# A change to a kernel

A Trainium2 kernel in raw Bass. Each change is traced through the code before it is run; then its result is given, and at the end why.

## The inputs

The reference program's inputs, by name, type and shape:

~~~text
L0_attn_x: float32 [2, 2048, 256]
L0_attn_Wq: float32 [256, 256]
L0_attn_bq: float32 [256]
L0_attn_Wk: float32 [256, 256]
L0_attn_bk: float32 [256]
L0_attn_Wv: float32 [256, 256]
L0_attn_bv: float32 [256]
L0_attn_Wo: float32 [256, 256]
L0_attn_bo: float32 [256]
L0_ffn_gamma_x: float32 [256]
L0_ffn_gamma_slot: float32 [256]
L0_ffn_slot_embeds: float32 [8, 128, 256]
L0_ffn_w1: float32 [256, 1024]
L0_ffn_w2: float32 [1024, 256]
L0_c: float32 [2, 256]
L0_wmod: float32 [256, 1536]
L1_attn_ln_gamma: float32 [256]
L1_attn_ln_beta: float32 [256]
L1_attn_W_in: float32 [256, 1160]
L1_attn_b_in: float32 [1160]
L1_attn_A_log: float32 [8]
L1_attn_D_skip: float32 [8]
L1_attn_dt_bias: float32 [8]
L1_attn_W_out: float32 [512, 256]
L1_attn_b_out: float32 [256]
L1_ffn_gate_w: float32 [16, 256]
L1_ffn_Wg: float32 [16, 512, 256]
L1_ffn_Wu: float32 [16, 512, 256]
L1_ffn_Wd: float32 [16, 256, 512]
L1_ffn_Ws_g: float32 [512, 256]
L1_ffn_Ws_u: float32 [512, 256]
L1_ffn_Ws_d: float32 [256, 512]
L1_c: float32 [2, 256]
L1_wmod: float32 [256, 1536]
~~~

## The kernel

This version passes the check below. Parts that the changes do not touch are left out, as marked.

~~~python
import concourse.bass as bass
from concourse import mybir
from contextlib import ExitStack
F32 = mybir.dt.float32
BF16 = mybir.dt.bfloat16
I32 = mybir.dt.int32
ALU = mybir.AluOpType
FR = mybir.dt.float32r
ACT = mybir.ActivationFunctionType
AX = mybir.AxisListType.X
P = 128
B, T, C = 2, 2048, 256
CH = C // P
NTB = T // P
# ... lines 15 to 20 left out
WINDOW = 16
# ... lines 22 to 26 left out
USED = []
def setup(nc, ctx):
    def sb(name, shape, dt=F32):
        return ctx.enter_context(nc.sbuf_tensor(name, shape, dt))
    def ps(name, shape, dt=F32):
        return ctx.enter_context(nc.psum_tensor(name, shape, dt))
    def sem(name):
# ... lines 34 to 43 stand in the diff
    nc.tensor.matmul(out, ah, bh, start=start, stop=False)
    nc.tensor.matmul(out, al, bh, start=False, stop=False)
    return nc.tensor.matmul(out, ah, bl, start=False, stop=stop)
# ... lines 47 to 56 left out
def finish_stats(nc, chain, powed, m, n0, n1, eps=LN_EPS):
# ... lines 58 to 70 left out
    def gpsimd():
        pool.wait_ge(chain, 7)
        pool.tensor_tensor(rstd, rstd, m.neghalf[:, n0:n1], ALU.pow).then_inc(powed, 1)
    return vector, gpsimd
def attention(nc, m, w):
    scale = float(C) ** -0.5
    with ExitStack() as ctx:
        sb, ps, sem = setup(nc, ctx)
# ... lines 79 to 139 left out
        block = ctx.enter_context(nc.Block())
# ... lines 141 to 223 left out
        gate = {0: None, 1: 0, 2: 1}
# ... lines 225 to 227 left out
        def _(sp):
            chunk = lambda v, c: v[:, c * 512:(c + 1) * 512].rearrange("(h p) n -> p h n", p=P)
            xt = w["x"].rearrange("(t p) c -> p t c", p=P)
            sp.dma_start(cc[:], w["c_cols"].rearrange("l p h b -> p l h b")).then_inc(s["c_in"], 16)
            sp.dma_start(wm[0][0], chunk(w["wmod0"], 0)).then_inc(wm_in[0][0], 16)
            sp.dma_start(m.x[:, tile(0):tile(0) + GT, :], xt[:, tile(0):tile(0) + GT, :]).then_inc(x_in[0], 16)
            sp.dma_start(wm[0][1], chunk(w["wmod0"], 1)).then_inc(wm_in[0][1], 16)
            sp.dma_start(m.x[:, tile(1):tile(1) + GT, :], xt[:, tile(1):tile(1) + GT, :]).then_inc(x_in[1], 16)
            sp.dma_start(wm[0][2], chunk(w["wmod0"], 2)).then_inc(wm_in[0][2], 16)
            for c in range(NMOD // 2):
                sp.dma_start(wm[1][c], chunk(w["wmod1"], c)).then_inc(wm_in[1][c], 16)
            for p in range(2, NGR):
                sp.dma_start(m.x[:, tile(p):tile(p) + GT, :], xt[:, tile(p):tile(p) + GT, :]).then_inc(x_in[p], 16)
            sp.dma_start(m.se, w["slot_embeds"].rearrange("(t p) c -> p t c", p=P)).then_inc(s["slots_in"], 16)
            sp.dma_start(gamma[:], w["gamma_slot"].partition_broadcast(P)).then_inc(s["slots_in"], 16)
            sp.wait_ge(s["lo_done"], at["m", len(MODS) - 1, 0] + 1)
            for k in range(NMOD):
                sp.dma_start(m.mod_dram[1][:, k, :], rows[k]).then_inc(s["stored"], 16)
            sp.wait_ge(s["stored"], 16 * NMOD)
            sp.wait_ge(s["gated"], B)
            sp.wait_ge(s["gated_rows"], B)
            sp.dma_start(gx, w["gamma_x"].partition_broadcast(P)).then_inc(s["gx_in"], 16)
            sp.wait_ge(s["x_done"], NT - NTB // 2)
            sp.dma_start(m.x_dram[:, NTB // 2:NTB, :], m.x[:, NT - NTB // 2:NT, :]).then_inc(s["stored"], 16)
            sp.wait_ge(s["stored"], 16 * NMOD + 16)
            sp.wait_ge(s["x_done"], NT)
        @block.gpsimd
        def _(pool):
# ... lines 256 to 259 left out
            nc.gpsimd.affine_select(out=m.ident[:], in_=m.ident[:], compare_op=ALU.not_equal, fill=1.0,
                                    base=0, pattern=[[-1, P]], channel_multiplier=1).then_inc(s["shaped"], 1)
            pool.wait_ge(s["shaped"], 1)
            nc.gpsimd.tensor_copy(m.identb[:], m.ident[:])
            nc.gpsimd.affine_select(out=m.mask[:], in_=m.mask[:], compare_op=ALU.is_ge, fill=NEG,
                                    base=WINDOW - P, pattern=[[1, 2 * P]], channel_multiplier=-1).then_inc(s["shaped"], 1)
# ... lines 266 to 268 left out
                nc.gpsimd.tensor_tensor(m.rstd[:, group], m.rstd[:, group], m.neghalf[:, group], ALU.pow).then_inc(s["powed"], 1)
# ... lines 270 to 305 left out
        def _(pe):
# ... lines 307 to 345 left out
            def turn(job):
                _, p, o = job
# ... lines 348 to 354 left out
            def turn_embeddings(job):
                _, k, half = job
# ... lines 357 to 361 left out
            def query(job):
                _, p, o = job
# ... lines 364 to 369 left out
            def value(job):
                _, p, o = job
# ... lines 372 to 403 left out
            def transposes(job):
                _, n, g = job
# ... lines 406 to 410 left out
            def weighted(job):
                _, n, g = job
# ... lines 413 to 440 left out
        def _(act):
# ... lines 442 to 537 left out
        def _(dve):
# ... lines 539 to 624 left out
            def update(n):
                b, it = ROWS[n]
                t, two = b * NTB + it, slice(n % 2, n % 2 + 1)
                dve.wait_ge(s["exp_done"], n + 1)
                nc.vector.reciprocal(rden[:, two], esum[:, two]).then_inc(s["rden_done"], 1)
                dve.wait_ge(s["rden_done"], n + 1)
                dve.wait_ge(s["rowed"], (own_q(n)[0] + 1) * GT)
                dve.wait_ge(s["pv_done"], probs_to[n + 1])
                nc.vector.scalar_tensor_tensor(out=m.x[:, t, :], in0=pO[:], scalar=rden[:, two], in1=m.x[:, t, :],
                                               op0=ALU.mult, op1=ALU.add).then_inc(s["x_done"], 1)
# ... lines 635 to 639 left out
            def stats(p):
# ... lines 641 to 751 left out
STATE, HEADS = 64, 8
INNER = 2 * C
# ... lines 754 to 760 left out
def soft_mixture(nc, m, w):
    with ExitStack() as ctx:
        sb, ps, sem = setup(nc, ctx)
        KB = 1024
# ... lines 765 to 804 left out
        m.cs = placed("cs", [P, NT, 4, HEADS], kept + 2 * W_BYTES)
        m.upto, cumT, m.after, m.ones = [placed(n, [P, P], kept + 22 * KB + k * KB // 2) for k, n in enumerate(("upto", "cumT", "after", "ones"))]
# ... lines 807 to 815 left out
        f_e, f_u, f_d, f_z, f_l, f_dA, f_cum = [placed("f_" + n, [P, P], area + (20 + 10 * (k // 4)) * KB + k % 4 * KB // 2)
# ... lines 817 to 824 left out
        PAIRS = NTB // 2
# ... lines 826 to 830 left out
        m.last_rows = [uh_[1][:, q % 2] for q in range(PAIRS - 2, PAIRS)]
# ... lines 832 to 844 left out
        names = ("stat_chain stat_powed centred normed squared clamped powed xn_done xT_ready xT_high xT_low "
                 "l_ready part_done max_done nmax_done exp_done raw_done top_done t_ready t_copied_a t_copied_d sl_ready rsum_done sl_scaled e_high "
                 "h_ready h_done y_ready y_done ones_done mt_ready rmax_done tops_kept tops_in shifted p_done o_ready "
                 "crs_done x_done w_in x_out x_back st_done small_in mods_in u_bias u_chain u_pow "
                 "u_cent u_h u_st u_mv u_var u_pow2 u_nb u_un u_add u_gate u_x u_last "
# ... lines 850 to 856 stand in the diff
        NH = NTB // 2
        parts = [("w1", 0), ("w1", 1), ("slots", 0), ("w2", 0), ("w2", 1)] + [("hid", n) for n in range(3)] + [("slots", 1)]
        parts += [("hid", n) for n in range(3, SH * HT)]
# ... lines 860 to 862 left out
        def staged(b, g):
            return (pT[:], upper_half)[g % 2] if b else (pT[:], pO[:], upper_half, pT[:])[g]
# ... lines 865 to 883 left out
        DECAYS = [(0, NTB, (0, "dt", PAIRS - 1, 0)), (NTB, NTB + m.decayed, (1, "dt", m.decayed // 2 - 1, 0))]
        dt_, wdt_, ecum_, cums_ = [m.cs[:, :, k, :] for k in range(4)]
        def decay_cols(k):
            a, z, _ = DECAYS[k]
# ... lines 888 to 903 left out
        def _(sp):
# ... lines 905 to 955 left out
            sp.wait_ge(s["y_ready"], B * E)
# ... lines 957 to 959 left out
            def decay_rows(k):
                sp.wait_ge(s["f_cumT"], k + 1)
                a, z, _ = DECAYS[k]
                sp.dma_start(m.cum_dram[a * HEADS:z * HEADS, :], cumT[0:(z - a) * HEADS, :]).then_inc(s["f_out"], 16)
            def first_stage():
                sp.wait_ge(s["o_ready"], B * NTB)
                sp.wait_ge(s["f_kept"], 1)
                sp.wait_ge(s["f_out"], 16)
                sp.wait_ge(s["f_turned"], 2)
                sp.dma_start(m.csb[:, 0], m.cs[:, 0]).then_inc(s["bb_in"], 16)
# ... lines 970 to 972 left out
            for q in range(PAIRS):
# ... lines 974 to 978 left out
                if q == 1:
                    sp.wait_ge(u_out[0], 16 * (PAIRS // 2 + 1))
# ... lines 981 to 984 left out
            sp.wait_ge(s["bb_in"], 48)
            sp.wait_ge(s["bias_in"], 32)
# ... lines 987 to 994 stand in the diff
                b, q = n // PAIRS, n % PAIRS
                tiles = slice(b * NTB + 2 * q, b * NTB + 2 * q + 2)
                pool.wait_ge(s["u_chain"], 7 * (n + 1))
                nc.gpsimd.tensor_tensor(m.rstd[:, tiles], m.rstd[:, tiles], m.neghalf[:, 0:2], ALU.pow).then_inc(s["u_pow"], 1)
            def state_rows(b):
                power(b * PAIRS)
                for q in range(PAIRS):
                    n = b * PAIRS + q
                    h, xq = rows_of(b, q), m.x[:, b * NTB + 2 * q:b * NTB + 2 * q + 2, :]
                    pool.wait_ge(s["u_var"], n + 1)
                    nc.gpsimd.tensor_tensor(urs[:, q % 2], urs[:, q % 2], m.neghalf[:, 0:2], ALU.pow).then_inc(s["u_pow2"], 1)
                    if q + 1 < PAIRS:
                        power(n + 1)
                    if b and q >= PAIRS - 3:
                        continue
                    pool.wait_ge(s["u_un"], n + 1)
                    nc.gpsimd.tensor_tensor(h, h, over(ubout[b][:], 2), ALU.add).then_inc(s["u_add"], 1)
                    pool.wait_ge(s["u_add"], n + 1)
# ... lines 1013 to 1018 stand in the diff
                    for g in range(NG):
                        pool.wait_ge(s["clamped"], g + 1)
                        nc.gpsimd.tensor_tensor(ss[:, g % 2], ss[:, g % 2], m.neghalf[:, 0:GT], ALU.pow).then_inc(s["powed"], 1)
                    state_rows(0)
                pool.wait_ge(s["h_ready"], (b + 1) * SH * HT)
                for a in range(SH):
                    nc.gpsimd.memset(sp_[a][:].rearrange("p (e c) -> p e c", c=PW)[:, :, C:PW], 1.0).then_inc(s["ones_done"], 1)
            pool.wait_ge(s["sl_ready"], B * E)
            for v in (m.upto, m.after, m.ones):
                nc.gpsimd.memset(v[:], 1.0).then_inc(s["ones_set"], 1)
            pool.wait_ge(s["ones_set"], 3)
            nc.gpsimd.affine_select(out=m.upto[:], in_=m.upto[:], compare_op=ALU.is_ge, fill=0.0,
                                    base=0, pattern=[[1, P]], channel_multiplier=-1).then_inc(s["shaped"], 1)
            nc.gpsimd.affine_select(out=m.after[:], in_=m.after[:], compare_op=ALU.is_gt, fill=0.0,
                                    base=0, pattern=[[-1, P]], channel_multiplier=1).then_inc(s["shaped"], 1)
            pool.wait_ge(s["y_ready"], B * E)
            state_rows(1)
        @block.vector
        def _(dve):
            def modulate(b, g):
                if g >= 2:
                    dve.wait_ge(s["xn_done"], XN_PARTS + (g - 1) * GT)
                else:
                    dve.wait_ge(s["y_ready"], b * E)
# ... lines 1043 to 1145 left out
            def update(b, t):
                n = b * NTB + t + 1
                r, xt = crs[:, t % 2:t % 2 + 1], m.x[:, b * NTB + t, :]
                dve.wait_ge(s["o_ready"], n)
                nc.vector.reciprocal(r, pO[:, t % 2, C:PW]).then_inc(s["crs_done"], 1)
                dve.wait_ge(s["crs_done"], n)
                nc.vector.scalar_tensor_tensor(out=xt, in0=pO[:, t % 2, 0:C], scalar=r, in1=xt,
                                               op0=ALU.mult, op1=ALU.add).then_inc(s["x_done"], 1)
                dve.wait_ge(s["x_done"], n)
                nc.vector.bn_stats(m.st[:, b * NTB + t, :], xt).then_inc(s["st_done"], 1)
# ... lines 1156 to 1227 left out
                nc.vector.tensor_scalar_add(u, e, 1.0).then_inc(s["f_u"], 1)
                dve.wait_ge(s["f_u"], k + 1)
                nc.vector.tensor_scalar_add(d, u, -1.0).then_inc(s["f_chain"], 1)
                dve.wait_ge(s["f_chain"], CHAIN * k + 1)
                nc.vector.tensor_scalar(z, d, 0.0, None, ALU.is_equal).then_inc(s["f_chain"], 1)
                dve.wait_ge(s["f_chain"], CHAIN * k + 2)
                nc.vector.tensor_tensor(d, d, z, ALU.add).then_inc(s["f_chain"], 1)
                dve.wait_ge(s["f_chain"], CHAIN * k + 3)
                nc.vector.reciprocal(d, d).then_inc(s["f_chain"], 1)
                nc.vector.tensor_tensor(z, z, e, ALU.mult).then_inc(s["f_chain"], 1)
                dve.wait_ge(s["f_chain"], CHAIN * k + 4)
                nc.vector.tensor_tensor(d, d, e, ALU.mult).then_inc(s["f_chain"], 1)
# ... lines 1240 to 1244 left out
                nc.vector.tensor_tensor(l, l, d, ALU.mult).then_inc(s["f_chain"], 1)
                dve.wait_ge(s["f_chain"], CHAIN * k + 7)
                dve.wait_ge(s["f_chain"], CHAIN * k + 5)
                nc.vector.tensor_tensor(l, l, z, ALU.add).then_inc(s["f_chain"], 1)
# ... lines 1249 to 1261 left out
                nc.vector.tensor_copy(f_cum[:, cols], decay_bank(k, 0)).then_inc(s["f_kept"], 1)
# ... lines 1263 to 1267 left out
                nc.vector.tensor_copy(cumT[0:rows, :], pL[0:rows, (2 + k) * GW:(2 + k) * GW + P]).then_inc(s["f_cumT"], 1)
# ... lines 1269 to 1430 left out
        def _(act):
# ... lines 1432 to 1615 left out
        def _(pe):
# ... lines 1617 to 1736 left out
                nc.tensor.matmul(decay_bank(k, 2)[0:STATE], m.ones[:, 0:STATE], dA, start=True, stop=True).then_inc(s["f_cum"], 1)
# ... lines 1738 to 1740 left out
                nc.tensor.transpose(pL[0:cols.stop, (2 + k) * GW:(2 + k) * GW + P], f_cum[:, cols], m.ident[:]).then_inc(s["f_turned"], 1)
# ... lines 1742 to 1845 left out
BITS = 30
RADIX = 16
HB = 4
KB = 1024
# ... lines 1850 to 1860 left out
def state_space(nc, m, w):
    with ExitStack() as ctx:
        sb, ps, sem = setup(nc, ctx)
        winh, winl, wogh, wogl, cumb = m.winh, m.winl, m.wogh, m.wogl, m.cumb
        uh, ul = m.uh, sb("g_ul", [P, B, CH, P], FR)
        cs, et = m.csb, m.etb
# ... lines 1867 to 1872 left out
        xs, dtx, xw, xD, zr, y = [wide6[:, k] for k in range(6)]
# ... lines 1874 to 1876 left out
        H = sb("g_H", [P, B, INNER])
        yh, yl = sb("g_yh", [P, INNER // P, P], FR), sb("g_yl", [P, INNER // P, P], FR)
        dskip = sb("g_dskip", [P, HEADS])
# ... lines 1880 to 1882 left out
        py, pi, pst, pyT = [ps("g_p" + n, [P, 512]) for n in ("y", "i", "st", "yT")]
# ... lines 1884 to 1886 left out
        NL = (NTB - m.decayed) * HEADS
        neg, cumT = sb("g_neg", [P, HEADS]), m.late_cumT
        f_e, f_u, f_d, f_z, f_l, f_dA, f_cum = [sb("g_f" + n, [P, NL]) for n in ("e", "u", "d", "z", "l", "dA", "cum")]
        by_head = lambda v: v[:].rearrange("p (t h) -> p t h", h=HEADS)
        dt_, wdt_, ecum_, cums_ = [m.cs[:, late, k, :] for k in range(4)]
        gw, minus_gw = sb("h_gw", [P, CH, EX]), sb("h_mgw", [P, CH, EX])
        mv, rs = sb("h_mv", [P, 2, 2]), sb("h_rs", [P, 2, 1])
        mn, sm, ex = sb("h_mn", [P, 2, 1]), sb("h_sm", [P, 2, 1]), sb("h_ex", [P, 2, EX])
# ... lines 1895 to 1911 stand in the diff
        NJ = NTB * B
        LAST = NJ + 8
        SPLITS = (25, 27, 29)
        PRIMED = 3
        tile = lambda n: n % B * NTB + n // B
# ... lines 1917 to 1928 stand in the diff
                if tile(n) == late.start:
                    sp.wait_ge(s["f_kept"], 1)
                    sp.wait_ge(s["f_out"], 16)
                if n >= B:
                    sp.wait_ge(s["dd_done"], (n - 1) * HEADS)
                    sp.wait_ge(s["t1_done"], n - 1)
                    sp.wait_ge(s["hs_done"], n - 1)
                    sp.wait_ge(s["xw_done"], n - 1)
                sp.dma_start(cs[:, b], m.cs[:, t]).then_inc(cs_in[b], 16)
                sp.dma_start(et[:, b], m.etot[:, t]).then_inc(cs_in[b], 16)
                sp.dma_start(cumb[:, b].rearrange("p h t -> p (h t)"),
                             m.cum_dram[t * HEADS:(t + 1) * HEADS, :].rearrange("h t -> (h t)").partition_broadcast(P)).then_inc(cs_in[b], 16)
            def rows(r):
                sp.wait_ge(s["sc_done"], r + 1)
                late_row = r >= NJ - HB
                sp.dma_start(m.y_dram[:, tile(r), :], m.x[:, tile(r), :]).then_inc(m.kept_late if late_row else kept_out[r // (NJ // 2)], 16)
                sp.dma_start(m.rows.rearrange("(t p) c -> p t c", p=P)[:, tile(r), :],
                             hx[:, r % HB]).then_inc(m.rows_late if late_row else rows_out[r % HB], 16)
# ... lines 1947 to 1949 left out
            sp.dma_start(gw[:], w["gate_wT"].rearrange("(h p) n -> p h n", p=P)).then_inc(s["gate_in"], 16)
# ... lines 1951 to 1955 left out
            sp.dma_start(m.mod[:, :, SB:GB + 1, :].rearrange("p b m c -> p b (m c)"),
                         m.mod_dram[1][:, SB:GB + 1, :].rearrange("b m c -> b (m c)").partition_broadcast(P)).then_inc(s["mods_in"], 16)
            stage(4)
            for dst, src in ((m.wg, w["Ws_gT"]), (m.wu, w["Ws_uT"]), (m.wd, w["Ws_dT"])):
                sp.dma_start(dst[:], src.rearrange("(h p) n -> p h n", p=P)).then_inc(s["shared_in"], 16)
            sp.wait_ge(s["f_cumT"], 1)
            sp.dma_start(m.cum_dram[late.start * HEADS:late.stop * HEADS, :], cumT[0:NL, :]).then_inc(s["f_out"], 16)
            for n in range(5, LAST):
# ... lines 1964 to 1967 left out
            sp.wait_ge(s["shared_in"], 48)
            for q in range(HB):
# ... lines 1970 to 2022 stand in the diff
                if n >= B:
                    act.wait_ge(s["ip_ready"], n - 2)
                    act.wait_ge(u_in[tile(n) * P // (T // 2)], 16)
                nc.scalar.copy(uh[:, n % B], turned(n)).then_inc(s["uh_done"], 1)
            def evacuate(n):
                b = n % B
                act.wait_ge(s["ip_ready"], n)
                act.wait_ge(s["st_ready"], max(n - 1, 0))
                nc.scalar.copy(bc[:, b, :, 0:STATE], pbc.rearrange("p (k n) -> p k n", k=2)).then_inc(s["bc_copied"], 1)
                act.wait_ge(s["xD_done"], max(n - 1, 0))
                for cols, src in px:
                    last = nc.scalar.copy(xs[:, b, cols], src)
                last.then_inc(s["xs_copied"], 1)
                act.wait_ge(s["yg_done"], max(n - 1, 0))
                nc.scalar.activation(zr[:, b], pz[:], ACT.Tanh, scale=0.5).then_inc(s["th_done"], 1)
                if is_job(n + 1):
                    act.wait_ge(s["xs_copied"], n + 1)
                    nc.scalar.copy(slabs[2], m.bias[:, 2 * SLAB:DT0]).then_inc(s["px_set"], 1)
            def gate_bias(n):
                act.wait_ge(s["zr_done"], n)
                act.wait_ge(s["xs_copied"], n)
                nc.scalar.copy(m.pL[:, P:P + 2 * SLAB], m.bias[:, 0:2 * SLAB]).then_inc(s["pz_set"], 1)
# ... lines 2045 to 2048 left out
            def by_state(n):
                act.wait_ge(s["bt_ready"], n + 1)
                act.wait_ge(s["i_ready"], max(n - 1, 0))
                nc.scalar.copy(bcT[:, n % B].rearrange("p a t -> p (a t)"), pbt[:, 0:2 * P]).then_inc(s["bt_copied"], 1)
# ... lines 2053 to 2099 left out
            def first_gelu(f):
# ... lines 2101 to 2103 left out
            def split_high(k):
# ... lines 2105 to 2148 left out
        def _(dve):
# ... lines 2150 to 2156 left out
            def gates(n):
                dve.wait_ge(s["th_done"], n + 1)
                nc.vector.scalar_tensor_tensor(out=zr[:, n % B], in0=zr[:, n % B], scalar=1.0, in1=pz[:],
                                               op0=ALU.add, op1=ALU.mult).then_inc(s["zr_done"], 1)
            def masked(n):
                dve.wait_ge(s["g_ready"], n + 1)
                nc.vector.tensor_tensor(gm[:, n % B], pbt[:, 2 * P:3 * P], m.upto[:], ALU.mult).then_inc(s["gm_done"], 1)
# ... lines 2164 to 2173 left out
                nc.vector.tensor_tensor(heads(y[:, b]), heads(pi[:]), wide(cs[:, b, 2]), ALU.mult).then_inc(s["t1_done"], 1)
# ... lines 2175 to 2180 left out
                    nc.vector.tensor_tensor(h, h, over(m.last_bout[:], 2), ALU.add).then_inc(s["last_rows"], 1)
                if part == 1:
                    dve.wait_ge(s["last_rows"], 3 * i + 1)
                    nc.vector.tensor_tensor(h, h, over(m.last_gate, 2), ALU.mult).then_inc(s["last_rows"], 1)
                if part == 2:
                    dve.wait_ge(s["last_rows"], 3 * i + 2)
                    nc.vector.tensor_tensor(xq, xq, h, ALU.add).then_inc(s["last_rows"], 1)
# ... lines 2188 to 2193 left out
            def update(n):
                b = n % B
                dve.wait_ge(s["hs_done"], n + 1)
                dve.wait_ge(s["st_ready"], n + 1)
                nc.vector.tensor_tensor(H[0:STATE, b], H[0:STATE, b], pst[0:STATE, :], ALU.add).then_inc(s["h_done"], 1)
# ... lines 2199 to 2202 left out
                nc.vector.tensor_tensor(y[:, b], py[:], y[:, b], ALU.add).then_inc(s["t2_done"], 1)
# ... lines 2204 to 2209 left out
                nc.vector.bn_stats(m.st[:, tile(n), :], xt).then_inc(s["stats"], 1)
# ... lines 2211 to 2213 left out
                nc.vector.bn_aggr(mv[:, r % 2], m.st[:, tile(r), :]).then_inc(s["mv_done"], 1)
                dve.wait_ge(s["mv_done"], r + 1)
                nc.vector.tensor_scalar(rs[:, r % 2], mv[:, r % 2, 1:2], LN_EPS, None, ALU.add).then_inc(s["ve_done"], 1)
# ... lines 2217 to 2230 left out
                nc.vector.tensor_reduce(mn[:, r % 2], pg, AX, ALU.min).then_inc(s["mn_done"], 1)
# ... lines 2232 to 2235 left out
                nc.vector.tensor_scalar(hx[:, r % HB, C:ROW], ex[:, r % 2], sm[:, r % 2], None, ALU.mult).then_inc(s["sc_done"], 1)
# ... lines 2237 to 2239 left out
                nc.vector.tensor_copy(m.sc[quarter, u % GT * P:(u % GT + 1) * P], pS[quarter, :]).then_inc(s["s_copied"], 1)
            def late_ratio():
                dve.wait_ge(s["f_exp"], 2)
                nc.vector.tensor_scalar_add(f_u[:], f_e[:], 1.0).then_inc(s["f_u"], 1)
                dve.wait_ge(s["f_u"], 1)
                nc.vector.tensor_scalar_add(f_d[:], f_u[:], -1.0).then_inc(s["f_chain"], 1)
                dve.wait_ge(s["f_chain"], 1)
                nc.vector.tensor_scalar(f_z[:], f_d[:], 0.0, None, ALU.is_equal).then_inc(s["f_chain"], 1)
                dve.wait_ge(s["f_chain"], 2)
                nc.vector.tensor_tensor(f_d[:], f_d[:], f_z[:], ALU.add).then_inc(s["f_chain"], 1)
                dve.wait_ge(s["f_chain"], 3)
                nc.vector.reciprocal(f_d[:], f_d[:]).then_inc(s["f_chain"], 1)
                nc.vector.tensor_tensor(f_z[:], f_z[:], f_e[:], ALU.mult).then_inc(s["f_chain"], 1)
                dve.wait_ge(s["f_chain"], 4)
                nc.vector.tensor_tensor(f_d[:], f_d[:], f_e[:], ALU.mult).then_inc(s["f_chain"], 1)
# ... lines 2255 to 2257 left out
                nc.vector.tensor_tensor(f_l[:], f_l[:], f_d[:], ALU.mult).then_inc(s["f_chain"], 1)
                dve.wait_ge(s["f_chain"], 7)
                dve.wait_ge(s["f_chain"], 5)
                nc.vector.tensor_tensor(f_l[:], f_l[:], f_z[:], ALU.add).then_inc(s["f_chain"], 1)
# ... lines 2262 to 2269 left out
            def late_kept():
# ... lines 2271 to 2273 left out
                nc.vector.tensor_copy(cums_, f_pc.rearrange("p (t h) -> p t h", h=HEADS)).then_inc(s["f_kept"], 1)
            def late_turned():
                dve.wait_ge(s["f_turned"], 1)
                dve.wait_ge(s["g_ready"], 5)
                nc.vector.tensor_copy(cumT[0:NL, :], f_pT).then_inc(s["f_cumT"], 1)
            def split_low(k):
                dve.wait_ge(s["split_high"], k + 1)
                dst, src, high = ((m.wgl[:], m.wg[:], m.wgh[:]), (m.wul[:], m.wu[:], m.wuh[:]),
                                  (m.hTr[:, :, 0:GW], m.hT[:, :, 0:GW], m.first_high[0][:]))[k]
                nc.vector.tensor_tensor(dst, src, high.bitcast(F32), ALU.subtract).then_inc(s["split_low"], 1)
            def first_gain():
                dve.wait_ge(s["shared_in"], 48)
                dve.wait_ge(s["mods_in"], 16)
                nc.vector.tensor_tensor(m.wd[:], m.wd[:], over(m.mod[:, 0, GB, :], FT), ALU.mult)
            def first_hidden(f):
                dve.wait_ge(s["first_gelu"], f + 1)
                dve.wait_ge(s["t2_done"], NJ)
                nc.vector.tensor_tensor(m.shared_hid[:, 0, f], xw[:, f], first[1][f][:], ALU.mult)
            def bit_values():
                nc.vector.memset(m.base, 1 << (BITS - 1)).then_inc(s["base"], 1)
                dve.wait_ge(s["base"], 1)
                dve.wait_ge(s["shifts"], 1)
                nc.vector.tensor_tensor(m.bits, m.base.to_broadcast([P, BITS]), m.bits, ALU.logical_shift_right)
            identq = m.ident[:].rearrange("p (q r) -> p q r", r=RX)
            def same_expert():
                nc.vector.tensor_reduce(m.same[:, 0, :], identq.rearrange("p q r -> p r q"), AX, ALU.add).then_inc(s["groups"], 1)
                dve.wait_ge(s["groups"], 1)
                nc.vector.tensor_copy(m.same[:, 1:GT, :], m.same[:, 0:1, :].to_broadcast([P, GT - 1, RX]))
            def quarters_below():
                nc.vector.memset(m.below[:, 0, :], 0.0)
                nc.vector.tensor_copy(m.below[:, 1, :], identq[:, 0, :]).then_inc(s["below0"], 1)
                dve.wait_ge(s["below0"], 1)
                nc.vector.tensor_tensor(m.below[:, 2, :], m.below[:, 1, :], identq[:, 1, :], ALU.add).then_inc(s["below1"], 1)
# ... lines 2307 to 2314 stand in the diff
            masked(0)
            for n in range(LAST):
                if is_job(n - 2):
# ... lines 2318 to 2320 left out
                if n < PRIMED - 1:
                    gates(n + 1)
# ... lines 2323 to 2340 left out
                if is_job(n):
                    update(n)
                if n == 0:
                    last_residual(1, 2)
                if n >= PRIMED - 1 and is_job(n + 1):
                    gates(n + 1)
# ... lines 2347 to 2374 left out
        def _(pe):
            def project(n):
                b = n % B
                pe.wait_ge(s["ul_done"], n)
                pe.wait_ge(s["px_set"], n)
                for i in (2, 1, 0):
                    if i == 1:
                        pe.wait_ge(s["pz_set"], n)
# ... lines 2383 to 2387 left out
                last.then_inc(s["ip_ready"], 1)
            def state_rows(n):
                for k in range(2):
                    last = nc.tensor.transpose(pbt[:, k * P:(k + 1) * P], bc[:, n % B, k, :], m.ident[:])
                last.then_inc(s["bt_ready"], 1)
            def await_bc(n):
                pe.wait_ge(s["bc_copied"], n + 1)
                pe.wait_ge(s["gm_done"], n)
            def correlate(n):
                b = n % B
                pe.wait_ge(s["bt_copied"], n + 1)
                nc.tensor.matmul(pbt[:, 2 * P:3 * P], bcT[:, b, 0, :], bcT[:, b, 1, :], start=True, stop=True).then_inc(s["g_ready"], 1)
            def turn_y(n):
                pe.wait_ge(s["yg_done"], n + 1)
# ... lines 2402 to 2404 left out
                last.then_inc(s["yT_ready"], 1)
            def states(n):
                b = n % B
                pe.wait_ge(s["h_done"], n)
                pe.wait_ge(s["t1_done"], n)
                pe.wait_ge(s["hT_copied"], max(n - 3, 0))
                nc.tensor.matmul(pi[:], bcT[:, b, 1, :], H[:, b], start=True, stop=True).then_inc(s["i_ready"], 1)
                pe.wait_ge(s["xw_done"], n + 1)
                if is_job(n + 1):
                    await_bc(n + 1)
                pe.wait_ge(s["s_copied"], max((n - 5) // B, 0))
                if n == 3:
                    pe.wait_ge(s["f_kept"], 1)
                nc.tensor.matmul(pst[:], bc[:, b, 0, :], xw[:, b], start=True, stop=True).then_inc(s["st_ready"], 1)
            def within(n):
                b = n % B
                pe.wait_ge(s["m_done"], n + 1)
                pe.wait_ge(s["dtx_done"], n + 1)
                pe.wait_ge(s["t2_done"], n)
                pe.wait_ge(s["ex_done"], max(n - 3, 0))
                for h in range(HEADS):
                    last = nc.tensor.matmul(py[:, h * HD:(h + 1) * HD], mt[:, h, :], dtx[:, b, h * HD:(h + 1) * HD],
                                            start=True, stop=True)
                last.then_inc(s["y_ready"], 1)
# ... lines 2429 to 2435 left out
            def turn_rows(r):
                pe.wait_ge(s["normed"], r + 1)
                pe.wait_ge(s["hT_copied"], r)
                pe.wait_ge(s["t1_done"], min(r + 4, NJ))
                for k in range(CH):
                    last = nc.tensor.transpose(pT[:, k * P:(k + 1) * P], hx[:, r % HB, k * P:(k + 1) * P], m.ident[:])
                last.then_inc(s["hT_ready"], 1)
            def logits(r):
                if r == 0:
                    pe.wait_ge(s["gate_done"], 1)
                pe.wait_ge(s["hT_copied"], r + 1)
# ... lines 2447 to 2456 left out
                nc.tensor.transpose(pS, by_tile[:, u % 2, :], m.ident[:]).then_inc(s["s_ready"], 1)
# ... lines 2458 to 2462 left out
                nc.tensor.matmul(f_pt, m.ones[:, 0:STATE], f_dA[:], start=True, stop=True).then_inc(s["f_cum"], 1)
            def late_turn():
                pe.wait_ge(s["f_kept"], 1)
                nc.tensor.transpose(f_pT, f_cum[:], m.ident[:]).then_inc(s["f_turned"], 1)
# ... lines 2467 to 2509 left out
def experts(nc, m, w, out, banks, shared_stored):
# ... lines 2511 to 2516 left out
    s, gathered, w_in, added = m.ks, m.gathered, m.w_in, m.added
# ... lines 2518 to 2698 left out
def shared_and_choice(nc, m, w, out):
    with ExitStack() as ctx:
        sb, ps, sem = setup(nc, ctx)
# ... lines 2702 to 2704 left out
        prefix, cand, add, follow = [sb("i_" + n, [P, 1], I32) for n in ("prefix", "cand", "add", "follow")]
        bits, io, lid, dmask, same, below = m.bits, m.io, m.lid, m.dmask, m.same, m.below
# ... lines 2707 to 2732 left out
        block = ctx.enter_context(nc.Block())
        NJ = NG * B
# ... lines 2735 to 2767 left out
        def _(sp):
            def store(g):
                sp.wait_ge(s["ob_done"], g + 1)
                sp.dma_start(out.rearrange("(t p) c -> p t c", p=P)[:, tiles(g), :], m.xr[g % 2][:]).then_inc(stored, 16)
                if g + 2 < NJ:
                    sp.wait_ge(stored, 16 * (g + 1))
                    residual(g + 2)
            def residual(g):
                sp.dma_start(m.xr[g % 2][:], m.y_dram[:, tiles(g), :]).then_inc(x_in[g % 2], 16)
            sp.dma_start(wd[1][:], w["Ws_dT"].rearrange("(h p) n -> p h n", p=P)).then_inc(m.wd_again, 16)
            residual(0)
            sp.wait_ge(m.kept_late, 16 * HB)
            residual(1)
            load_expert(sp, m, w, 0)
            load_expert(sp, m, w, 1)
            for g in range(5):
                store(g)
            sp.wait_ge(s["ix"], 1)
            for q in range(NQ):
                sp.dma_start(rows[q * 16:(q + 1) * 16, :].rearrange("r (a b) -> r a b", a=8), ix[:, q, :]).then_inc(s["rows_in"], 16)
            for g in range(5, NJ):
                store(g)
            of_sync(sp)
        @block.gpsimd
        def _(pool):
            g = nc.gpsimd
            g.memset(dmask, 1.0).then_inc(s["dm"], 1)
            pool.wait_ge(s["dm"], 1)
            g.affine_select(out=dmask, in_=dmask, compare_op=ALU.is_ge, fill=0.0, base=0,
                            pattern=[[-RADIX, 8]], channel_multiplier=1).then_inc(s["dm"], 1)
            pool.wait_ge(s["dm"], 2)
            g.affine_select(out=dmask, in_=dmask, compare_op=ALU.is_ge, fill=0.0, base=RADIX - 1,
                            pattern=[[RADIX, 8]], channel_multiplier=-1).then_inc(s["dm"], 1)
            pool.wait_ge(m.rows_late, 16 * HB)
            pool.wait_ge(s["listed"], 1)
            gather_expert(nc, m, 0)
            gather_expert(nc, m, 1)
            of_gpsimd(pool)
        @block.scalar
        def _(act):
            def places(c):
                act.wait_ge(s["R0"], (c + 1) * NTB // CHUNKS)
                one = merged(part(R, c)[:, :, :, 1, :])
                nc.scalar.activation(one, one, ACT.Copy, scale=lid).then_inc(s["R1"], 1)
            def next_high(g):
                nc.scalar.copy(high(g), m.hT[:, :, tokens(g)]).then_inc(s["x_high"], 1)
            next_high(1)
            for n in range(DONE, NJ * FT):
                act.wait_ge(s["gu_ready"], made(n + 1))
                act.wait_ge(s["hid_done"], made(n - 1))
                nc.scalar.activation(act_g[:, n % 2], pg[:, n % 2], ACT.Gelu).then_inc(s["gelu_done"], 1)
                if n % FT == 0 and n // FT + 1 < NJ:
                    next_high(n // FT + 1)
                if n == 5 * FT:
                    places(0)
                if n == 5 * FT + 1:
                    places(1)
                if n == 5 * FT + 3:
                    places(2)
                if n == 6 * FT:
                    places(3)
                if n == 6 * FT + 2:
                    act.wait_ge(s["red"], 1)
                    act.wait_ge(m.w_in[0], 48)
                if 6 * FT + 2 <= n < 6 * FT + 5:
                    j = n - 6 * FT - 2
                    nc.scalar.copy(m.wh[0][:, j], m.wf[:, 0, j]).then_inc(m.ks["wh_done"], 1)
                if n == NJ * FT - 1:
                    act.wait_ge(m.ks["t_ready"], 1)
                    nc.scalar.copy(m.xh[:, 0], pT).then_inc(m.ks["xh_done"], 1)
            of_scalar(act)
        @block.tensor
        def _(pe):
# ... lines 2841 to 2855 left out
            def products():
                pe.wait_ge(s["R1"], CHUNKS)
                pe.wait_ge(s["A0"], CHUNKS)
                for q in range(NQ):
                    for t in range(NTB):
                        last = nc.tensor.matmul(pI[:, q], A[:, t, q * 8:(q + 1) * 8, :].rearrange("p e a -> p (e a)"),
                                                R[:, t, q * 8:(q + 1) * 8].rearrange("p e k b -> p (e k b)"),
                                                start=t == 0, stop=t == NTB - 1)
                last.then_inc(s["i_ready"], 1)
# ... lines 2865 to 2917 left out
        def _(dve):
# ... lines 2919 to 2930 left out
                v.scalar_tensor_tensor(out=add[:], in0=ptotal, scalar=float(CAP), in1=bit, op0=ALU.is_ge, op1=ALU.mult).then_inc(s["add"], 1)
# ... lines 2932 to 3055 left out
def program(nc, a, out):
    m = Shared()
    USED.clear()
# ... lines 3059 to 3065 left out
    with ExitStack() as ctx:
        sb, ps, sem = setup(nc, ctx)
# ... lines 3068 to 3072 left out
        m.neghalf, m.st = sb("neghalf", [P, NT]), sb("st", [P, NT, 6])
        m.mean, m.rstd, m.tmp = sb("mean", [P, NT]), sb("rstd", [P, NT]), sb("tmp", [P, NT])
        m.idx = sb("idx", [P, 2 * RX], I32)
        with ExitStack() as scope:
            sb, _, _ = setup(nc, scope)
# ... lines 3078 to 3080 left out
            with ExitStack() as inner:
                sb, _, _ = setup(nc, inner)
                m.wqkh, m.wqkl = sb("wqkh", [P, CH, C], FR), sb("wqkl", [P, CH, C], FR)
                m.wvoh, m.wvol = sb("wvoh", [P, B, CH, C], FR), sb("wvol", [P, B, CH, C], FR)
# ... lines 3085 to 3097 stand in the diff
            m.uT, m.sc = sb("uT", [P, CH, B * T]), sb("sc", [P, GW])
            m.hT, m.uT_at = m.uT, nc.sbuf_base - (CH * B * T + GW) * 4
            m.wg, m.wu, m.wd = sb("ws_g", [P, CH, FE]), sb("ws_u", [P, CH, FE]), sb("ws_d", [P, FT, C])
            m.rows = nc.dram_tensor("rows_dram", [B * T, ROW], F32).ap()
            lows_at = nc.sbuf_base - 3 * 4 * KB
            split = lambda name, shape, offset, dt=FR: nc.alloc_sbuf_tensor_at("ws_" + name, shape, dt, offset=offset)
            m.wgh, m.wuh = split("gh", [P, CH, FE], m.x_at), split("uh", [P, CH, FE], m.x_at + 4 * KB)
            m.wgl, m.wul = split("gl", [P, CH, FE], lows_at), split("ul", [P, CH, FE], lows_at + 4 * KB)
            m.bits, m.base = m.mean[:, 0:BITS].bitcast(I32), m.mean[:, BITS:BITS + 1].bitcast(I32)
            m.io, m.lid, m.dmask = m.tmp[:, 0:RADIX], m.tmp[:, RADIX:RADIX + 1], m.rstd[:, 0:8]
            m.same, m.below = [m.mod[:, 0, GA, k * P:(k + 1) * P].rearrange("p (q r) -> p q r", r=RX) for k in range(2)]
            m.hTr = split("hTr", [P, CH, B * T], m.uT_at)
            m.first_high = [split(f"high{k}", [P, CH, GW], m.x_at + (16 + 4 * k) * KB) for k in range(2)]
            m.xr = [split(f"xr{k}", [P, GT, C], m.x_at + (24 + 4 * k) * KB, F32) for k in range(2)]
            with ExitStack() as inner:
                sb, _, _ = setup(nc, inner)
                m.hx = sb("h_hx", [P, HB, ROW])
                assert nc.sbuf_base <= m.area_at + 30 * KB - 512
                sb("g_cumb_kept", [P, (m.area_at + 30 * KB - 512 + 8 * KB - nc.sbuf_base) // 4])
                m.uh = sb("g_uh", [P, B, CH, P], FR)
                m.late_cumT = sb("g_late_cumT", [P, P])
                sb("g_kept", [P, (m.area_at + 88 * KB - nc.sbuf_base) // 4])
# ... lines 3120 to 3126 stand in the diff
            m.area = sb("k_area", [P, 54 * KB // 4])
            area_at = nc.sbuf_base - 54 * KB
            at = lambda name, shape, offset, dt=FR: nc.alloc_sbuf_tensor_at("k_" + name, shape, dt, offset=offset)
# ... lines 3130 to 3136 left out
            names = ("t_ready xh_done xl_done wh_done wl_done gu_ready gelu_done hid_done hh_done hl_done o_ready eo_done score_kept "
                     "part_ready part_done gate_ready").split()
            m.ks = {n: sem("k_" + n) for n in names}
            m.stored, m.wd_again = sem("k_stored"), sem("k_wd_again")
            m.gathered, m.w_in, m.added = [[sem(f"k_{n}{k}") for k in range(2)] for n in ("gathered", "w_in", "added")]
# ... lines 3142 to 3175 left out
~~~

## The check

Each version is built for the chip and then run in the instruction-level simulator with its race detector on. The run must end, and the outputs must be finite and agree with the reference within bounds. A version can fail by a data race, a semaphore race, a deadlock, NaN or inf, wrong values, a read of memory that it has not written, or a refusal by the build. The simulator fills memory that was never written with NaN and refuses most reads of bytes that still belong to an earlier tile. The race detector takes semaphore waits and drains, with what follows from them, as order. Queue order serves between TensorE's matmuls and transposes, except in the row-tile case below; on another engine it does not order a compute instruction's write after an earlier compute instruction's read, whatever the distance. It also counts as data races, when nothing orders them, two engines on one PSUM bank and 32-partition quadrant, reads included; two matmuls from different row tiles of one tiling mode into one bank and quadrant; and two Pool instructions in which different Q7 cores both read or both write the same 16 partitions, the cores being counted from each operand's start partition. A wait on an engine's compute instruction covers its earlier compute instructions. Most reads of SBUF or PSUM bytes last written under another tensor's name are refused, padding included.

## Change 1, to the kernel above

~~~diff
--- before.py
+++ after.py
@@ -34,10 +34,10 @@
         USED.append(nc.alloc_semaphore(name))
         return USED[-1]
     return sb, ps, sem
-def recycle(nc):
-    nc.clear_and_free_semaphores(list(USED))
+def spent():
+    done = list(USED)
     USED.clear()
-    nc.all_engine_barrier()
+    return done
 def over(row, n):
     return row.unsqueeze(1).to_broadcast([row.shape[0], n, row.shape[-1]])
 def exact_matmul(nc, out, ah, al, bh, bl, start, stop):
@@ -850,7 +850,7 @@
                  "win_in winh winl wout_in gates_in wog wogh ones_set shaped bias_in bb_in u0_in "
                  "vectors_in f_exp f_u f_chain f_log f_dA f_cum f_sums f_kept f_turned f_cumT f_out").split()
         s = {n: sem("d_" + n) for n in names}
-        u_out = [sem(f"d_u_out{k}") for k in range(2)]
+        u_out = m.u_out
         block = ctx.enter_context(nc.Block())
         last_vector, last_gpsimd = finish_stats(nc, s["stat_chain"], s["stat_powed"], m, NTB, NT)
         HALF = T // 2
@@ -987,8 +987,6 @@
             sp.wait_ge(s["u0_in"], 16 * B)
             sp.wait_ge(s["f_out"], 32)
             sp.wait_ge(s["w_in"], 32 * B)
-            for k in range(2):
-                sp.wait_ge(u_out[k], 16 * PAIRS)
         @block.gpsimd
         def _(pool):
             def power(n):
@@ -1013,6 +1011,7 @@
                     nc.gpsimd.tensor_tensor(h, h, over(umod[b][:, GA], 2), ALU.mult).then_inc(s["u_gate"], 1)
                     pool.wait_ge(s["u_gate"], n + 1)
                     nc.gpsimd.tensor_tensor(xq, xq, h, ALU.add).then_inc(s["u_x"], 1)
+            nc.clear_and_free_semaphores(m.attention_sems)
             for b in range(B):
                 if b:
                     last_gpsimd()
@@ -1895,17 +1894,20 @@
         pT, pg, pS = pi[:, 0:CH * P], py[:, 0:EX], pst[:, 0:P]
         f_pc, f_ps, f_pt, f_pT = pst[:, P:P + NL], pst[:, 2 * P:2 * P + NL], pst[0:STATE, 3 * P:3 * P + NL], pbt[0:NL, 3 * P:4 * P]
         staged = lambda n: (n + 1) // B * 48
-        names = ("loaded px_set pz_set split_high split_low gain0 first_ready first_gelu base shifts bits groups same below0 below1 below ip_ready bc_copied xs_copied th_done bt_ready bt_copied g_ready gm_done "
+        names = ("loaded px_set pz_set ip_ready bc_copied xs_copied th_done bt_ready bt_copied g_ready gm_done "
                  "zr_done zeroed dd_done le_done m_done dtx_done xw_done xD_done i_ready st_ready y_ready "
                  "t1_done t2_done added hs_done h_done yg_done yT_ready yh_done yl_done o_ready x_done uh_done ul_done "
-                 "gate_in shared_in gate_done stats mv_done ve_done powed scaled normed hT_ready hT_copied "
-                 "lg_ready mn_done ex_done rc_done sc_done bt2_done s_ready s_copied last_rows "
-                 "a_in mods_in f_exp f_neg f_u f_chain f_log f_dA f_cum f_sums f_kept f_turned f_cumT f_out").split()
+                 "gate_in gate_done last_rows a_in mods_in").split()
+        row_names = ("stats mv_done ve_done powed scaled normed hT_ready hT_copied "
+                     "lg_ready mn_done ex_done rc_done sc_done bt2_done s_ready s_copied shared_in "
+                     "split_high split_low gain0 first_ready first_gelu base shifts bits groups same below0 below1 below").split()
+        late_names = "f_exp f_neg f_u f_chain f_log f_dA f_cum f_sums f_kept f_turned f_cumT f_out".split()
         s = {n: sem("g_" + n) for n in names}
+        late_s = {n: nc.alloc_semaphore("g_" + n) for n in late_names}
+        s |= late_s
         u_in = [sem(f"g_u_in{k}") for k in range(2 * B)]
         cs_in = [sem(f"g_cs_in{b}") for b in range(B)]
-        rows_out = [sem(f"g_rows{q}") for q in range(HB)]
-        kept_out = [sem(f"g_kept_out{k}") for k in range(2)]
+        rows_out, kept_out = [], []
         block = ctx.enter_context(nc.Block())
         heads = lambda t: t.rearrange("p (h d) -> p h d", h=HEADS)
         wide = lambda col, p=P: col.unsqueeze(2).to_broadcast([p, HEADS, HD])
@@ -1917,12 +1919,68 @@
         turned = lambda n: m.uT[:, :, tile(n) * P:(tile(n) + 1) * P] if n >= B else m.u0[:, n]
         is_job = lambda n: 0 <= n < NJ
         first = [[m.pL[:, (2 * h + f) * GW:(2 * h + f + 1) * GW] for f in range(2)] for h in range(2)]
+        @block.gpsimd
+        def _(pool):
+            def products(n):
+                b = n % B
+                pool.wait_ge(s["xs_copied"], n + 1)
+                pool.wait_ge(cs_in[b], staged(n))
+                pool.wait_ge(s["y_ready"], max(n - 1, 0))
+                nc.gpsimd.tensor_tensor(heads(dtx[:, b]), heads(xs[:, b]), wide(cs[:, b, 0]), ALU.mult).then_inc(s["dtx_done"], 1)
+                pool.wait_ge(s["st_ready"], max(n - 1, 0))
+                nc.gpsimd.tensor_tensor(heads(xw[:, b]), heads(xs[:, b]), wide(cs[:, b, 1]), ALU.mult).then_inc(s["xw_done"], 1)
+            def skip(n):
+                b = n % B
+                pool.wait_ge(s["added"], max(n - 1, 0))
+                nc.gpsimd.tensor_tensor(heads(xD[:, b]), heads(xs[:, b]), wide(dskip[:]), ALU.mult).then_inc(s["xD_done"], 1)
+            def add_skip(n):
+                b = n % B
+                pool.wait_ge(s["xD_done"], n + 1)
+                pool.wait_ge(s["t1_done"], n + 1)
+                nc.gpsimd.tensor_tensor(y[:, b], y[:, b], xD[:, b], ALU.add).then_inc(s["added"], 1)
+            def gate(n):
+                b = n % B
+                pool.wait_ge(s["t2_done"], n + 1)
+                nc.gpsimd.tensor_tensor(y[:, b], y[:, b], zr[:, b], ALU.mult).then_inc(s["yg_done"], 1)
+            def inverse_root(r):
+                pool.wait_ge(s["ve_done"], r + 1)
+                nc.gpsimd.tensor_tensor(rs[:, r % 2], rs[:, r % 2], m.neghalf[:, 0:1], ALU.pow).then_inc(s["powed"], 1)
+            def constants():
+                g = nc.gpsimd
+                g.iota(m.bits, pattern=[[1, BITS]], base=0, channel_multiplier=0).then_inc(s["shifts"], 1)
+                g.iota(m.io, pattern=[[1, RADIX]], base=0, channel_multiplier=0, allow_small_or_imprecise_dtypes=True)
+                g.iota(m.lid, pattern=[[0, 1]], base=0, channel_multiplier=1, allow_small_or_imprecise_dtypes=True)
+            nc.clear_and_free_semaphores(m.mixture_sems)
+            s.update({n: sem("g_" + n) for n in row_names})
+            rows_out.extend(sem(f"g_rows{q}") for q in range(HB))
+            kept_out.extend(sem(f"g_kept_out{k}") for k in range(2))
+            pool.wait_ge(s["loaded"], 16)
+            products(0)
+            skip(0)
+            for n in range(LAST):
+                if n == 2:
+                    constants()
+                if n == 16:
+                    nc.clear_and_free_semaphores(list(late_s.values()))
+                if is_job(n - 2):
+                    inverse_root(n - 2)
+                if is_job(n + 1):
+                    products(n + 1)
+                if is_job(n):
+                    add_skip(n)
+                if is_job(n + 1):
+                    skip(n + 1)
+                if is_job(n):
+                    gate(n)
         @block.sync
         def _(sp):
             sp.dma_start(neg[:], w["A_log"].partition_broadcast(P)).then_inc(s["a_in"], 16)
             sp.dma_start(dskip[:], w["D_skip"].partition_broadcast(P)).then_inc(s["loaded"], 16)
             def inputs(k):
                 cols = slice(k * T // 2, (k + 1) * T // 2)
+                for parity in range(2):
+                    if k >= 2:
+                        sp.wait_ge(m.u_out[parity], 16 * (NTB // 4 * B - (2 if k == 2 else 0)))
                 sp.dma_start(m.uT[:, :, cols], m.uT_dram[:, :, cols]).then_inc(u_in[k], 16)
             def stage(n):
                 b, t = n % B, tile(n)
@@ -1970,53 +2028,6 @@
                 sp.wait_ge(rows_out[q], 16 * (NJ // HB - 1))
             sp.wait_ge(kept_out[0], 16 * NJ // 2)
             sp.wait_ge(kept_out[1], 16 * (NJ // 2 - HB))
-        @block.gpsimd
-        def _(pool):
-            def products(n):
-                b = n % B
-                pool.wait_ge(s["xs_copied"], n + 1)
-                pool.wait_ge(cs_in[b], staged(n))
-                pool.wait_ge(s["y_ready"], max(n - 1, 0))
-                nc.gpsimd.tensor_tensor(heads(dtx[:, b]), heads(xs[:, b]), wide(cs[:, b, 0]), ALU.mult).then_inc(s["dtx_done"], 1)
-                pool.wait_ge(s["st_ready"], max(n - 1, 0))
-                nc.gpsimd.tensor_tensor(heads(xw[:, b]), heads(xs[:, b]), wide(cs[:, b, 1]), ALU.mult).then_inc(s["xw_done"], 1)
-            def skip(n):
-                b = n % B
-                pool.wait_ge(s["added"], max(n - 1, 0))
-                nc.gpsimd.tensor_tensor(heads(xD[:, b]), heads(xs[:, b]), wide(dskip[:]), ALU.mult).then_inc(s["xD_done"], 1)
-            def add_skip(n):
-                b = n % B
-                pool.wait_ge(s["xD_done"], n + 1)
-                pool.wait_ge(s["t1_done"], n + 1)
-                nc.gpsimd.tensor_tensor(y[:, b], y[:, b], xD[:, b], ALU.add).then_inc(s["added"], 1)
-            def gate(n):
-                b = n % B
-                pool.wait_ge(s["t2_done"], n + 1)
-                nc.gpsimd.tensor_tensor(y[:, b], y[:, b], zr[:, b], ALU.mult).then_inc(s["yg_done"], 1)
-            def inverse_root(r):
-                pool.wait_ge(s["ve_done"], r + 1)
-                nc.gpsimd.tensor_tensor(rs[:, r % 2], rs[:, r % 2], m.neghalf[:, 0:1], ALU.pow).then_inc(s["powed"], 1)
-            def constants():
-                g = nc.gpsimd
-                g.iota(m.bits, pattern=[[1, BITS]], base=0, channel_multiplier=0).then_inc(s["shifts"], 1)
-                g.iota(m.io, pattern=[[1, RADIX]], base=0, channel_multiplier=0, allow_small_or_imprecise_dtypes=True)
-                g.iota(m.lid, pattern=[[0, 1]], base=0, channel_multiplier=1, allow_small_or_imprecise_dtypes=True)
-            pool.wait_ge(s["loaded"], 16)
-            products(0)
-            skip(0)
-            for n in range(LAST):
-                if n == 2:
-                    constants()
-                if is_job(n - 2):
-                    inverse_root(n - 2)
-                if is_job(n + 1):
-                    products(n + 1)
-                if is_job(n):
-                    add_skip(n)
-                if is_job(n + 1):
-                    skip(n + 1)
-                if is_job(n):
-                    gate(n)
         @block.scalar
         def _(act):
             def high(n):
@@ -2307,8 +2318,10 @@
                 dve.wait_ge(s["below1"], 1)
                 nc.vector.tensor_tensor(m.below[:, 3, :], m.below[:, 2, :], identq[:, 2, :], ALU.add)
             low(1)
+            gates(0)
+            for k in range(2):
+                dve.wait_ge(m.u_out[k], 16 * NTB // 4 * B)
             nc.vector.memset(H[:], 0.0)
-            gates(0)
             nc.vector.memset(by_tile, 0.0)
             for part in range(3):
                 last_residual(0, part)
@@ -3085,13 +3098,15 @@
                 m.qb, m.wr, m.kq = sb("qb", [P, CH]), sb("wr", [P, C]), sb("kq", [P, 1])
                 m.identb = sb("identb", [P, P], BF16)
                 attention(nc, m, a)
+            m.attention_sems = spent()
             m.csb = m.mod[:, 1, GA, 0:B * 4 * 8].rearrange("p (b k h) -> p b k h", b=B, k=4)
             m.etb = m.mod[0:64, 1, GA, B * 4 * 8:B * 5 * 8].rearrange("p (b h) -> p b h", b=B)
             banks = ctx.enter_context(ExitStack())
             _, ps, _ = setup(nc, banks)
             m.pL = ps("pL", [P, T])
+            m.u_out = [nc.alloc_semaphore(f"d_u_out{k}") for k in range(2)]
             soft_mixture(nc, m, a)
-        recycle(nc)
+        m.mixture_sems = spent()
         with ExitStack() as scope:
             sb, _, _ = setup(nc, scope)
             m.rows_late, m.kept_late = nc.alloc_semaphore("rows_late"), nc.alloc_semaphore("kept_late")
@@ -3120,7 +3135,7 @@
                 m.dlm = sb("g_dlm", [P, 3, HEADS, P])
                 state_space(nc, m, a)
             banks.close()
-            recycle(nc)
+            spent()
             sb, _, sem = setup(nc, scope)
             NTOK, WN = B * CAP // P, CH * FE
             m.xe, m.wf = sb("k_xe", [P, 2, NTOK, ROW]), sb("k_wf", [P, 2, 3, WN])
~~~

### Trace

1. Hunks in order.
- `recycle` (clear, free, barrier) becomes `spent()`, which only returns the list and empties `USED`.
- The mixture takes `u_out` from `m.u_out`, made with `alloc_semaphore` and so outside `USED`.
- The mixture's SP loses its final `u_out` waits for 16 * PAIRS.
- The mixture's Pool clears `m.attention_sems`.
- State space splits its names into `names`, `row_names` and `late_names`. `late_s` stays outside `USED`. `rows_out` and `kept_out` start empty.
- The Pool block moves first. It clears `m.mixture_sems`, allocates the row semaphores, and clears `late_s` at `n == 16`.
- SP `inputs(k)` waits on `m.u_out` for k >= 2.
- DVE runs `gates(0)` earlier, then waits on `m.u_out`, then memsets `H`.
- `program` drops both `recycle` calls.

2. Do names exist when traced? `s.update({n: sem("g_" + n) for n in row_names})` and the two `extend` calls run in the Pool body. That body now stands before SP, ACT, DVE and PE. `inverse_root` reads `ve_done` only when called, after the update. `rows_out[r % HB]` on SP indexes a list of 4. The new name lists together hold every old name printed, `shared_in` and `mods_in` included. No lookup fails.

3. Attention clear. It is the first Pool operation of the mixture's block. The old `recycle` had its barrier after the clear and none before, so in the passing code the block's own end had to order the engines. Attention's SP ends with `stored` at 16 * NMOD + 16 and `x_done` at NT. The waits for `gx_in` are left out. No printed mixture line uses an attention semaphore. Nothing printed fails here.

4. `u_out` counts. There are 16 pair stores over two parities, 8 each. `NTB // 4 * B` = 4 * 2 = 8, so the full count is 128, matching 16 * PAIRS = 128. For k == 2 the wait is 16 * 6 = 96. Columns 2048:3072 are batch 1 pairs 0..3, overall 8..11, and the sixth store of each parity is number 10 or 11. Could a seventh store's increments fill the 96? That depends on whether each store of a parity waits for the previous one, and those lines are left out. `inputs(3)` waits for the full 128. `H` is written after both 128 waits. Which other tiles lie over the old store sources is not printed.

5. Mixture clear and row semaphores. The Pool clears, then reaches `products(0)`, which increments `dtx_done` and `xw_done`. `shared_in` is incremented after `stage(4)`, where SP waits `xw_done` >= 3, so that increment follows the clear. `within(0)` waits `dtx_done` >= 1 before its `ex_done` wait. `states(0)` is different: `pe.wait_ge(s["hT_copied"], max(n - 3, 0))` comes before `pe.wait_ge(s["xw_done"], n + 1)`. Its value is 0, so it cannot block. Whether a zero wait is emitted or judged is not shown. Where `bit_values` is called is also left out, though `shifts` comes from Pool iteration 2.

6. The late clear. At `n == 16` the Pool clears all twelve `f_` semaphores. What has the Pool waited for by then? Iteration 15 ended with `products(16)`, `add_skip(15)`, `skip(16)` and `gate(15)`: `cs_in[0]` at `staged(16)` = 8 * 48 = 384, `t1_done` 16 and `t2_done` 16. So the clear is after stage 16 landed, and after DVE and PE work on job 15. The printed PE wait on `f_kept` at job 3 and the DVE chain should be behind it.

7. SP's late waits. `sp.wait_ge(s["f_cumT"], 1)` precedes stage 5, so it is ordered. The store that follows increments `f_out` by 16 on completion. The only printed wait for it is in `stage(n)`: `if tile(n) == late.start:` then `f_kept` >= 1 and `f_out` >= 16. With `tile(n) = n % B * NTB + n // B` and a late start at NTB + decayed, as `NL = (NTB - m.decayed) * HEADS` implies, this n is 2 * decayed + 1.

8. Trips for that number.
- decayed 6: n = 13. Stage 13 is awaited by `products(13)`, before the clear, so it is safe.
- decayed 8: n = 17. The Pool learns of stage 17 only in `products(17)`, which stands after the clear in iteration 16. SP's `f_kept` and `f_out` waits at stage 17 stand ahead of its `xw_done` >= 16 wait and need nothing behind the clear, so clear and wait are unordered.
- decayed 12: n = 25. Before it, stage 24 needs `xw_done` >= 23, reached in Pool iteration 21. The wait for `f_kept` >= 1 is after the clear and would see 0.

The value of `m.decayed` is left out. The mixture runs its second decay after the dt of pair `m.decayed // 2 - 1`. The rows kept for state space are only pairs PAIRS - 2 onward, and deferral starts at PAIRS - 3. That design speaks for a late part of a few tiles, so decayed is likely 10 to 14.

9. For any decayed >= 8, which shows first? The Pool knows of no wait for `f_out` when it clears it. The Trainium skill's DMA page gives completion only through the full semaphore count; SP going on to issue stage 16 on the same queue proves nothing about the store. So the clear may itself be unordered with the increment. It is met at iteration 16, before SP could hang at stage 25.

10. Other moves. `gates(0)` before the `H` memset needs only `th_done` and `pz`. `zr` and `H` are separate tiles, so that order is free. After state space `spent()` clears nothing, so its semaphores stay taken while the mixture and attention numbers are free again. That total cannot be formed from the printed lines.

11. Weighing. The first likely fault is the clear of `late_s` at iteration 16 against the `f_out` increment and SP's late-start waits, a semaphore race. It falls away only if decayed is 7 or less. Behind it comes the hang at the late stage, and less likely the zero-valued wait on `hT_copied`. If the late part starts early enough, the riskiest remaining access is the `uT_dram` read at 96, and a pass is then plausible. The forecast is a semaphore race.

Verdict before the run: it fails with a semaphore race (chance of passing: 39 in 100).

### Result

The version failed with a data race.

~~~text
RaceCondition: Single-core race (core 0)
READ(g_H) without proper synchronization with prior op WRITE(g_H) which is DVE instruction #1478, but this READ is only synchronized with DVE instructions through #1477.
Prior Instruction I-12336 : DVE Memset wait:S[d_u_out1]>=128 out=[dt.float32@g_H_set:[[1024, 128], [1, 1024]]] mode=Const constant=0 
Current Instruction I-13934 :  PE Matmult wait:S[g_hT_copied]>=0 out=[dt.float32@g_pi_set:[[512, 128], [1, 512]]] in=[dt.float32@g_H_set:[[1024, 128], [1, 512]], dt.float32@g_bcT_set+128:[[512, 128], [1, 128]]] start_tensor_calc=True stop_tensor_calc=True tile_size=(128, 128) tile_position=(0, 0)  update:S[g_i_ready]++1
~~~

## Trying a fix

The message sets DVE #1478, `nc.vector.memset(H[:], 0.0)` carrying the wait `d_u_out1` >= 128, against the PE matmul in `states(0)` that reads `H[:, b]` into `g_pi`. PE is ordered only through DVE #1477. In `states(0)` the waits on `h_done`, `t1_done` and `hT_copied` are all for 0, and `xw_done` is awaited only after this matmul, so nothing names the memset. Before the change the memset stood ahead of `gates(0)`. That call increments `zr_done`, `gate_bias(1)` waits for it and raises `pz_set`, and `project(1)` waits for `pz_set`; likely this chain covered the memset. The change put `gates(0)` first, and the chain stops short. One repair is to put the zeroing before an increment that PE awaits. Restoring that order needs no new semaphore and keeps both `u_out` waits ahead of `H`.

~~~diff
--- before.py
+++ after.py
@@ -2319,8 +2319,8 @@
                 nc.vector.tensor_tensor(m.below[:, 3, :], m.below[:, 2, :], identq[:, 2, :], ALU.add)
             low(1)
-            gates(0)
             for k in range(2):
                 dve.wait_ge(m.u_out[k], 16 * NTB // 4 * B)
             nc.vector.memset(H[:], 0.0)
+            gates(0)
             nc.vector.memset(by_tile, 0.0)
             for part in range(3):
~~~

The increment of `zr_done` again follows the memset, so the order PE had in the passing kernel returns. The stores behind `u_out` were issued in the mixture, so waiting before `gates(0)` closes no cycle, and no semaphore is added. What remains is what the race may have hidden: the clear of `late_s` at `n == 16` against `f_out`, which depends on the left-out `m.decayed`, and later reuse of cleared semaphores. A pass is more likely than not. Chance of passing: 73 in 100.

The patched version passed the check.

The pass confirms that the order of `gates(0)` and the memset decides the fault. The patch cures it, though the patched version was not run on a chip. That PE is covered through `pz_set` rests on left-out loops, a guess the try marks as likely. Given up is the early `gates(0)`, which now stands behind both `u_out` waits. The clear of `late_s` that the forecast feared raised no objection.

## Why change 1 failed

By the check's rule, a wait on an engine's compute instruction covers its earlier compute instructions and says nothing of later ones. The memset of `H` has no increment, so before the change it was protected only by standing ahead of the `zr_done` increment in `gates(0)`.

A chip would be exposed too (not run). The engine queues are independent, and DVE now waits for the stores after `gates(0)` and before zeroing. PE may read stale bytes of `H` into `pi`, which `t1` scales into `y`.

The trace in hindsight. Step 10 went wrong: "`zr` and `H` are separate tiles, so that order is free." It compared buffers and never asked whose signal carried the memset. Following `zr_done` to `gate_bias`, `pz_set` and `project` would have shown that `gates(0)` was the likely carrier. Step 5 quoted the zero-valued `hT_copied` wait in `states(0)` but looked only at the semaphore, not at the `H` read behind it.

Steps 8, 9 and 11 rested the forecast on a guess of 10 to 14 for `m.decayed`. The arithmetic from the assumed late start holds, but the patched version keeps the clear at `n == 16` and passes. No fault the check objects to is there, and the late stage hang that step 8 describes for 12 is ruled out in that run. The zero wait is emitted, as the message shows, and is no fault in the patched version either.

To carry over. When a change moves a write behind an increment that used to follow it, list the readers that were ordered through that increment. Evaluate each reader's waits on the first trip, where counts such as `n` are zero.
